# A change to a kernel

A Trainium2 kernel in raw Bass. Each change is traced through the code before it is run; then its result is given, and at the end why.

## The inputs

From the reference program:

~~~python
kernel_name = 'mk_recurrent_d2_jaxref_r8_dbd1b8'
~~~

The reference program's inputs, by name, type and shape:

~~~text
L0_attn_hidden_states: float32 [8, 256, 256]
L0_attn_wq: float32 [256, 256]
L0_attn_bq: float32 [256]
L0_attn_wk: float32 [256, 256]
L0_attn_bk: float32 [256]
L0_attn_wv: float32 [256, 256]
L0_attn_bv: float32 [256]
L0_attn_wo: float32 [256, 256]
L0_attn_bo: float32 [256]
L0_ffn_Wr: float32 [8, 256]
L0_ffn_Wg: float32 [8, 176, 256]
L0_ffn_Wu: float32 [8, 176, 256]
L0_ffn_Wd: float32 [8, 256, 176]
L0_ffn_Wsg: float32 [352, 256]
L0_ffn_Wsu: float32 [352, 256]
L0_ffn_Wsd: float32 [256, 352]
L1_attn_Wq: float32 [2048, 256]
L1_attn_Wk: float32 [2048, 256]
L1_attn_Wv: float32 [2048, 256]
L1_attn_Wg: float32 [2048, 256]
L1_attn_Wo: float32 [256, 2048]
L1_attn_Ws1: float32 [16, 256]
L1_attn_Ws2: float32 [1024, 16]
L1_attn_bs2: float32 [1024]
L1_attn_g_norm_weight: float32 [128]
L1_ffn_rg_w: float32 [16, 256]
L1_ffn_ru_w: float32 [16, 256]
L1_ffn_extra_scale: float32 [16]
L1_ffn_extra_bias: float32 [16]
L1_ffn_Wg: float32 [16, 176, 256]
L1_ffn_Wu: float32 [16, 176, 256]
L1_ffn_Wd: float32 [16, 256, 176]
L1_ffn_Sg: float32 [352, 256]
L1_ffn_Su: float32 [352, 256]
L1_ffn_Sd: float32 [256, 352]
~~~

## The kernel

This version passes the check below. Parts that the changes do not touch are left out, as marked.

~~~python
from contextlib import ExitStack
import numpy as np
import concourse.bass as bass
from concourse import mybir
F32 = mybir.dt.float32
BF16 = mybir.dt.bfloat16
F32R = mybir.dt.float32r
ALU = mybir.AluOpType
ACT = mybir.ActivationFunctionType
AX = mybir.AxisListType
P = 128
BATCH, SEQ, D = 8, 256, 256
# ... lines 13 to 16 left out
TURNS = TOK // CH
# ... lines 18 to 23 left out
PAIRS = NH0 // 2
SLOTS = 2 * PAIRS
BLK = 3 * P
RING = 4
LAG, BACK = 3, 2
FIRST = 16, 18
ALL = TURNS * SLOTS
# ... lines 31 to 36 left out
NH1, DK, M = 16, 128, 64
# ... lines 38 to 42 left out
PAIR1 = NH1 // 2
# ... lines 44 to 55 left out
RINGT = 4
# ... lines 57 to 60 left out
W1O = NH1 * HW
WCOLS = W1O + NH1 * D
W0V = W1O
W0S = W0F
assert W0V + HPQ * CT * D <= WCOLS and W0F + E0 * EW <= (NH1 - 2) * HW and E1 * EW <= WCOLS
def w1_head(h):
    return (NH1 - 1 - h) * HW
class Count:
    def __init__(self, sem, per, base=0):
        self.sem, self.per, self.base = sem, per, base
    def at(self, turn, n):
        return turn * self.per + (self.base + n)
def build(nc, A, out, phases=3):
    with ExitStack() as ctx:
# ... lines 75 to 78 left out
        def count(name, per):
            return Count(sem(name), per)
        ps = ctx.enter_context(nc.psum_tensor("ps", [P, 8, 512], F32))
# ... lines 82 to 97 left out
        keep_a = sb("keep_a", [P, BLK])
        keep_w = sb("keep_w", [P, BLK])
        causal = weights[:, W0S + NH1 * M:W0S + NH1 * M + P]
        s1w = sb("s1w", [P, KC, RS])
        tri_r, ones_r = sb("tri_r", [P, P], F32R), sb("ones_r", [P, P], F32R)
        s1_split, s2_split = sb("s1_split", [RS, SEQ], F32R), sb("s2_split", [RS, NH1 * M], F32R)
# ... lines 104 to 141 left out
        class Norm:
            def __init__(self, loop, tiles, banks, shared=False, all_xn=None):
# ... lines 144 to 147 left out
                self.stats_done = count(loop + "_stats_done", tiles)
                self.mean_done = count(loop + "_mean_done", tiles)
                self.var_done = count(loop + "_var_done", 1)
                self.rstd_done = count(loop + "_rstd_done", 1)
                self.xn_ready = count(loop + "_xn_ready", tiles)
                self.xn_turned = count(loop + "_xn_turned", KC)
                self.xT_ready = count(loop + "_xT_ready", KC)
# ... lines 155 to 184 left out
                for kc in range(KC):
                    self.pe_turn(pe, t, kc)
            def pe_turn(self, pe, t, kc, banks=None):
                if kc == 0:
                    pe.wait_ge(self.xn_ready.sem, self.xn_ready.at(t, self.T))
                for c in range(self.T):
                    last = pe.transpose((banks or self.banks)[kc][:, c * P:(c + 1) * P], self.xn_of(t, c)[:, kc * P:(kc + 1) * P], ident[:, :])
                last.then_inc(self.xn_turned.sem, 1)
            def act_all(self, act, t):
                for kc in range(KC):
                    self.act_copy(act, t, kc)
            def act_copy(self, act, t, kc, banks=None):
                act.wait_ge(self.xn_turned.sem, self.xn_turned.at(t, KC if self.shared and not banks else kc + 1))
                act.copy(self.xT[:, kc, :], (banks or self.banks)[kc]).then_inc(self.xT_ready.sem, 1)
        eps_row, eps_dk, zeros = minus_half[:, 16:32], minus_half[:, 32:32 + ST * 2], minus_half[:, 48:49]
        stack = part(0, RINGQ, 2, SEQ)
        halves = part(RINGQ * 2 * SEQ, 2, 2, CH)
        FULL_AT = RINGQ * 2 * SEQ + 4 * CH
        full = work[:, FULL_AT:FULL_AT + 2 * CH].rearrange("p (a n) -> p a n", a=2)
        assert FULL_AT + 2 * CH <= SPLIT1
        used["attention"] = SPLIT1
        oT0 = carve("attention", KC, CH)
        prob = carve("attention", RING, 2, BLK)
        probT = carve("attention", RINGT, 2, BLK)
        inv_wide = carve("attention", ST * NH0, HD0)
        nmax = carve("attention", RING, ST, 2)
        total = carve("attention", 2, ST, NH0)
        inv0 = carve("attention", ST * NH0)
        BLOCKS_AT = SPLIT1 + 2 * 512 + 32
        assert BLOCKS_AT >= SPLIT1 + KC * CH
        used["blocks"] = BLOCKS_AT
        NORM0_WORDS = KC * CH + CT * 10
        xb = carve("blocks", RINGX, D)
        yb = carve("blocks", RINGY, D)
        xbT = carve("blocks", 2, 2 * D)
        out_thb = carve("blocks", 2, D)
        h_pad = carve("blocks", 2, HCOLS)
        hbT = carve("blocks", 2, HCOLS)
        th_b = carve("blocks", 2, FS0)
        used["stay"] = max(used["attention"] + NORM0_WORDS, used["blocks"])
        XN_AT = used["stay"]
        XN = carve("stay", TILES, D)
        norm0 = Norm("attention", CT, [ps[:, kc, :] for kc in range(KC)], all_xn=XN)
        assert used["attention"] <= XN_AT
        S = work[:, S_AT:LEFT].rearrange("p (c d) -> p c d", c=TILES)
        v0 = weights[:, W0V:W0V + HPQ * CT * D].rearrange("p (j c d) -> p j c d", j=HPQ, c=CT)
        bias_wide = oT0[:, :, 0:P]
        xn_late, xT_late = S[:, 2:2 + TILES - LATE, :], S[:, 8:10, :]
        yk = xb.rearrange("p (a k) d -> p a k d", a=2)
        zb = yb
        HEADS2 = 2 * SLOTS
        proj_done, full_ready = count("proj_done", PROJ), count("full_ready", PROJ)
        upper_ready, lower_ready = count("upper_ready", PROJ), count("lower_ready", PROJ)
        halves_written = [sem(f"halves_written{n}") for n in range(2)]
        stack_loaded = [sem(f"stack_loaded{n}") for n in range(RINGQ)]
        v_done, v_ready = count("v_done", 2), count("v_ready", 2 * HPQ)
        scores_done = count("scores_done", HEADS2)
# ... lines 242 to 248 stand in the diff
        s0_done, s0_ready = count("s0_done", 2), count("s0_ready", 2)
        lg0_done, lg0_copied = count("logits0_done", 1), count("logits0_copied", 1)
        bias_done0, bias_ready0 = sem("out_bias_done"), sem("out_bias_ready")
        xg_zeroed, s_zeroed = sem("xg_zeroed"), sem("s_zeroed")
        class Route:
            def __init__(self, name, experts, top, blocks, words, lower, loop, keep, before=None):
                self.E, self.top, self.NB, self.words, self.lower = experts, top, blocks, words, lower
                def signal(what, done):
                    return Count(before.signals[what].sem, 0, done) if before else Count(sem("route_" + what), 0)
                names = "shifted", "exp_done", "mask_ready", "ranked", "rank_read", "slots_ready", "blocks_ready", "scattered"
                self.signals = {n: signal(n, 16 * TILES * K0 if n == "scattered" else 1) for n in names}
                (self.shifted, self.exp_done, self.mask_ready, self.ranked, self.rank_read, self.slots_ready,
                 self.blocks_ready, self.scattered) = self.signals.values()
                self.step_sem, self.steps = (before.step_sem, before.steps) if before else (sem("route_step"), [0])
                E = experts
                self.logits = carve(loop, TILES, E if top == K0 else 2 * E)
                self.probs = carve(loop, TILES, E)
                self.left, self.hot = carve(loop, TILES, E), carve(loop, TILES, E)
                self.raised = carve(loop, TILES, E) if top == K1 else None
                at = used[loop]
                self.sel = carve(loop, top, TILES, E)
                self.mask_b = carve(loop, TILES + 1, E, dt=BF16)
                self.pos = carve(loop, TILES + 1, E)
                used[loop] = max(used[loop], at + blocks * E)
                self.cube = work[:, at:at + blocks * E].rearrange("p (b e) -> p b e", e=E)
                self.best, self.first = carve(loop, TILES), carve(loop, TILES)
                self.at = carve(loop, top, TILES)
                self.count = carve(loop, E)
                self.blocks, self.start, self.end = carve(loop, E), carve(loop, E), carve(loop, E)
                self.owner = carve(loop, blocks)
                self.coef = carve(keep, top, TILES)
                self.index = carve(keep, top, TILES, dt=mybir.dt.int32)
                self.expert = carve(keep, blocks, dt=mybir.dt.int32)
            def step(self, eng, ins):
                self.steps[0] += 1
                ins.then_inc(self.step_sem, 1)
                eng.wait_ge(self.step_sem, self.steps[0])
            def row(self, ap):
                return ap.unsqueeze(2).broadcast_to([P, TILES, self.E])
            def dve_shift(self, dve, scores, out):
                self.step(dve, dve.tensor_reduce(self.best, scores, AX.X, ALU.max))
                dve.tensor_tensor(out, scores, self.row(self.best), ALU.subtract).then_inc(self.shifted.sem, 1)
            def act_exp(self, act, shifted, scale=1.0):
                act.wait_ge(self.shifted.sem, self.shifted.at(0, 1))
                act.activation(self.hot, shifted, ACT.Exp, scale=scale).then_inc(self.exp_done.sem, 1)
            def act_gate(self, act, done):
                act.activation(self.hot, self.logits[:, :, 0:self.E], ACT.Tanh, scale=0.5).then_inc(done, 1)
            def dve_gated(self, dve, done):
                E = self.E
                dve.wait_ge(done, 1)
                self.step(dve, dve.scalar_tensor_tensor(self.left, self.hot, 1.0, self.logits[:, :, 0:E], ALU.add, ALU.mult))
                self.step(dve, dve.tensor_tensor(self.left, self.left, self.logits[:, :, E:2 * E], ALU.mult))
            def dve_score(self, dve):
                self.step(dve, dve.scalar_tensor_tensor(self.left, self.left, -1.0, self.left, ALU.mult, ALU.max))
                self.dve_shift(dve, self.left, self.probs)
            def dve_softmax(self, dve):
                self.dve_total(dve)
# ... lines 306 to 361 left out
            def dve_counts(self, dve):
                self.step(dve, dve.tensor_scalar(self.count, self.pos[:, TILES, :], 1.0 / P, (P - 1) / (2.0 * P),
                                                 ALU.mult, ALU.add))
                self.step(dve, dve.tensor_scalar(self.end, self.count, 8388608.0, None, ALU.add))
# ... lines 366 to 428 left out
        def pair_of(g):
            t, s = divmod(g, SLOTS)
# ... lines 431 to 443 left out
        def pe_attention0(pe):
# ... lines 445 to 506 left out
                        pe.wait_ge(full_ready.sem, full_ready.at(t + 1, 3))
                        heads(t + 1, 3, 6)
            def upper_bank(t, s):
                if t == 0:
                    if s == 0:
                        logits(7)
                    if s == 4:
                        pe.wait_ge(lg0_copied.sem, lg0_copied.at(0, 1))
                        bias_row()
                else:
                    if s == 6:
                        turn_inverse(t - 1, 1)
                    if s == 8:
                        project(t - 1, 1)
                if s == 10 and t < TURNS:
                    if t:
                        pe.wait_ge(s0_ready.sem, s0_ready.at(t - 1, 2))
                    else:
                        pe.wait_ge(bias_ready0, 2)
                    values(1)
                if t < TURNS - 1:
                    routed = t == TURNS - 2
                    if s == 12:
                        pe.wait_ge(v_ready.sem, v_ready.at(t, 2 * HPQ))
                        norm0.pe_turn(pe, t + 1, 0, [rows7, rows7])
                    if s == 14:
                        pe.wait_ge(norm0.xT_ready.sem, norm0.xT_ready.at(t + 1, 1))
                        norm0.pe_turn(pe, t + 1, 1, [rows7, rows7])
                    if s == 16 and routed:
                        pe.wait_ge(norm0.xT_ready.sem, norm0.xT_ready.at(t + 1, 2))
                        logits(7)
                    if s == FIRST[routed]:
                        pe.wait_ge(norm0.xT_ready.sem, norm0.xT_ready.at(t + 1, 2))
                        if routed:
                            pe.wait_ge(lg0_copied.sem, lg0_copied.at(t + 1, 1))
                        heads(t + 1, 0, 7)
                    if s == FIRST[routed] + 2:
                        pe.wait_ge(full_ready.sem, full_ready.at(t + 1, 1))
                        heads(t + 1, 1, 7)
            def scores(g):
                _, _, _, _, rows = pair_of(g)
                n = g // 2
                if g % 2 == 0:
                    pe.wait_ge(stack_loaded[n % RINGQ], 16 * (n // RINGQ + 1))
                if g >= 2:
                    pe.wait_ge(exp_done.sem, exp_done.at(0, 2 * g - 2))
                heads = [(2 * (g % 2) + hh, stack[32 * r:32 * r + 32, n % RINGQ, 0, :], stack[32 * r:32 * r + 32, n % RINGQ, 1, :])
                         for hh, r in enumerate(rows)]
                for bank, q, k in heads:
                    pe.matmul(ps[:, bank, 0:SEQ], q[:, P:SEQ], k[:, 0:SEQ], start=True, stop=True)
                for bank, q, k in heads:
                    pe.matmul(ps[:, bank, SEQ:BLK], q[:, 0:P], k[:, 0:P], start=False, stop=True,
                              skip_group_check=True)
                for bank, q, k in heads:
                    pe.matmul(ps[:, bank, P:BLK], ident_b[:, :], causal_b[:, :], start=False, stop=True,
                              skip_group_check=True).then_inc(scores_done.sem, 1)
            def turn(g, hh):
                pe.wait_ge(exp_done.sem, exp_done.at(0, 2 * g + hh + 1))
# ... lines 565 to 571 stand in the diff
                last.then_inc(prob_turned.sem, 1)
            def pv(g):
                t, bb, mt, j, _ = pair_of(g)
                if g % PAIRS == 0:
                    pe.wait_ge(v_ready.sem, v_ready.at(t, HPQ * (bb + 1)))
                    if bb == 1 and t < TURNS - 1:
                        pe.wait_ge(full_ready.sem, full_ready.at(t + 1, 2))
                    if bb == 0 and 0 < t < TURNS - 1:
                        pe.wait_ge(lg0_copied.sem, lg0_copied.at(t, 1))
# ... lines 581 to 587 stand in the diff
                              pT[:, 0:SEQ], start=j == 0, stop=False, skip_group_check=True)
                for r, pT in four:
                    pe.matmul(ps[r:r + 32, 6 + bb, at + P:at + SEQ], v0[:, j, ST * bb + 1, mt * P + r:mt * P + r + 32],
                              pT[:, SEQ:BLK], start=False, stop=j == HPQ - 1,
                              skip_group_check=True).then_inc(pv_done.sem, 1)
            pe.wait_ge(norm0.xT_ready.sem, norm0.xT_ready.at(0, KC))
            for n in range(PROJ):
                heads(0, n, 2 + n)
            values(0)
            pe.wait_ge(consts_loaded, NCONST)
            pe.wait_ge(bias_done, 5)
            for g in range(ALL + 9):
                t, s = divmod(g, SLOTS)
                if g < ALL:
                    scores(g)
                lower_bank(t, s)
                upper_bank(t, s)
                for hh in range(2):
                    if LAG <= g < ALL + LAG:
# ... lines 607 to 612 stand in the diff
            act.wait_ge(proj_done.sem, proj_done.at(t, n + 1))
            if index >= 2:
                act.wait_ge(lower_ready.sem, lower_ready.at(0, index - 1))
            act.activation(full[:, n % 2, :], ps[:, bank, :], ACT.Identity, bias=(bqs, BK)[which][:, mt:mt + 1],
                           scale=(HD0 ** -0.5, 1.0)[which]).then_inc(full_ready.sem, 1)
        def act_attention0(act):
            def values(t, c):
                act.wait_ge(v_done.sem, v_done.at(t, c + 1))
                for j in range(HPQ):
                    four = slice(j * HD0, (j + 1) * HD0)
                    act.copy(v0[:, j, 2 * c:2 * c + 2, :].rearrange("p a (g w) -> p (a g) w", w=HPQ * HD0)[:, :, four],
                             ps[:, 6 + c, :].rearrange("p (a w) -> p a w", w=HPQ * HD0)[:, :, four]).then_inc(v_ready.sem, 1)
            def logits(turn, bank):
                act.wait_ge(lg0_done.sem, lg0_done.at(turn, 1))
                act.copy(route0.logits[:, turn * CT:(turn + 1) * CT, :].rearrange("p c e -> p (c e)"), ps[:, bank, 0:CT * E0])\
                   .then_inc(lg0_copied.sem, 1)
            def copy_out(t, bb):
                act.wait_ge(pv_done.sem, pv_done.at(t, NH0 * (bb + 1)))
                act.copy(oT0[:, :, bb * SEQ:(bb + 1) * SEQ], ps[:, 6 + bb, :].rearrange("p (k q) -> p k q", k=KC))\
                   .then_inc(o_copied.sem, 1)
            def beside(t, s):
                if t < TURNS - 1 and s == 0:
                    logits(t, 6 if t else 7)
                if t and s == 4:
                    copy_out(t - 1, 1)
                if t == TURNS:
                    return
                if s == 10:
                    values(t, 1)
                if t < TURNS - 1:
                    routed = t == TURNS - 2
                    if s in (12, 14):
                        norm0.act_copy(act, t + 1, (s - 12) // 2, [ps[:, 7, :]] * KC)
                    if s == 16 and routed:
                        logits(t + 1, 7)
                    if s == 18 and routed:
                        route0.act_exp(act, route0.left)
                    if s in (FIRST[routed], FIRST[routed] + 2):
                        act_heads(act, t + 1, (s - FIRST[routed]) // 2, 7)
                    if s == 26:
                        values(t + 1, 0)
                    if s in (28, 30):
                        act_heads(act, t + 1, 2 + (s - 28) // 2, 6)
                if s == 20:
                    copy_out(t, 0)
            def exponentials(g):
                bb = g // PAIRS % 2
                if g >= RING:
                    act.wait_ge(prob_turned.sem, prob_turned.at(0, 2 * (g - RING) + 2))
                act.wait_ge(max_ready.sem, max_ready.at(0, 2 * g + 2))
                for hh in range(2):
                    h = head_of(g, hh)
                    pr, sc = prob[:, g % RING, hh, :], ps[:, 2 * (g % 2) + hh, :]
                    act.activation(pr[:, 0:P], sc[:, SEQ:BLK], ACT.Exp, bias=nmax[:, g % RING, 0, hh:hh + 1],
                                   accum_out=total[:, bb, 0, h:h + 1])
                    act.activation(pr[:, P:BLK], sc[:, 0:SEQ], ACT.Exp, bias=nmax[:, g % RING, 1, hh:hh + 1],
                                   accum_out=total[:, bb, 1, h:h + 1]).then_inc(exp_done.sem, 1)
            values(0, 0)
# ... lines 671 to 684 stand in the diff
                dve.wait_ge(inv_ready.sem, inv_ready.at(t, bb + 1))
                dve.tensor_copy(inv_wide, inv0.unsqueeze(2).broadcast_to([P, ST * NH0, HD0]))\
                   .then_inc(wide_ready.sem, 1)
            def normalise(t, bb):
                dve.wait_ge(inv_turned.sem, inv_turned.at(t, bb + 1))
                seq = oT0[:, :, bb * SEQ:(bb + 1) * SEQ]
                dve.tensor_tensor(seq, seq,
                                  ps[:, 6 + bb, :].rearrange("p (k q) -> p k q", k=KC), ALU.mult).then_inc(o_ready.sem, 1)
            def keep_out(t, bb):
                at = t * CT + ST * bb
                if at == ZB:
                    dve.wait_ge(xg_zeroed, 16 * ZERO_PARTS)
                dve.wait_ge(s0_done.sem, s0_done.at(t, bb + 1))
                dve.tensor_tensor(S[:, at:at + ST, :], ps[:, 6 + bb, :].rearrange("p (c d) -> p c d", c=ST),
                                  out_bias[:, :].unsqueeze(1).broadcast_to([P, ST, D]), ALU.add).then_inc(s0_ready.sem, 1)
            def beside(t, s):
                def x_next(c, n):
                    return x_res[:, (t + 1) * CT + c:(t + 1) * CT + c + n, :]
                if t == 0 and s == 4:
                    dve.wait_ge(bias_done0, 1)
                    dve.tensor_tensor(out_bias[:, :], ps[:, 7, D:2 * D], out_bias[:, :], ALU.add).then_inc(bias_ready0, 1)
                if t:
                    if s == 2:
                        inverse(t - 1, 1)
                    if s == 6:
                        normalise(t - 1, 1)
                    if s == 8:
                        keep_out(t - 1, 1)
                if t < TURNS:
                    if s == 18:
                        inverse(t, 0)
                    if s == 22:
                        normalise(t, 0)
                    if s == 24:
                        keep_out(t, 0)
                if t < TURNS - 1:
                    if s == 3:
                        if t == 0:
                            dve.wait_ge(x_loaded, 16)
                        norm0.dve_stats(dve, t + 1, x_next)
                    if s == 7:
                        norm0.dve_scale(dve, t + 1, x_next)
                if t == TURNS - 2:
                    if s == 17:
                        dve.wait_ge(lg0_copied.sem, lg0_copied.at(t + 1, 1))
                        route0.dve_shift(dve, route0.logits, route0.left)
                    if s == 19:
                        route0.dve_softmax(dve)
                    if s == 21:
                        route0.dve_best(dve, 0)
                    if s == 23:
                        route0.dve_choose(dve, 0)
                        route0.dve_strike(dve, 0)
                    if s == 26:
                        route0.dve_best(dve, 1)
                    if s == 28:
                        route0.dve_choose(dve, 1)
                        route0.dve_strike(dve, 1)
                    if s == 30:
                        route0.dve_mask(dve)
                if t == TURNS - 1:
                    if s == 2:
                        route0.dve_slots_of(dve, 6)
                    if s == 4:
                        route0.dve_owners(dve)
            def largest(g):
                sc = ps[:, 2 * (g % 2):2 * (g % 2) + 2, :]
                dve.wait_ge(scores_done.sem, scores_done.at(0, 2 * g + 2))
                dve.tensor_reduce(nmax[:, g % RING, 0, :], sc[:, :, SEQ:BLK], AX.X, ALU.max, negate=True)\
                   .then_inc(max_ready.sem, 1)
                dve.tensor_reduce(nmax[:, g % RING, 1, :], sc[:, :, 0:SEQ], AX.X, ALU.max, negate=True)\
                   .then_inc(max_ready.sem, 1)
            for g in range(ALL + 9):
# ... lines 758 to 764 stand in the diff
            def expert_of(b):
                if b == 0:
                    pe.wait_ge(route0.blocks_ready.sem, route0.blocks_ready.at(0, 1))
                offset[b] = pe.value_load(route0.expert[0:1, b:b + 1], min_val=0, max_val=(E0 - 1) * EW)
            def turn_x(n):
                m = n - NB0 - BEHIND
                if n < NB0:
                    pe.wait_ge(xb_loaded[n % RINGX], 16 * (n // RINGX + 1))
                if n >= 2:
                    pe.wait_ge(x_copied, n - 1)
                if m >= 2:
                    pe.wait_ge(lg1_copied, m - 1)
                if n < UNITS:
                    src = xb[:, n % RINGX, :] if n < NB0 else XN[:, n - NB0, :]
                    for kc in range(KC):
                        last = pe.transpose(ps[:, n % 2, kc * P:(kc + 1) * P], src[:, kc * P:(kc + 1) * P], ident[:, :])
                if m >= 0:
                    pe.wait_ge(xn1_ready, m + 1)
                    for kc in range(KC):
                        last = pe.transpose(ps[:, n % 2, D + kc * P:D + (kc + 1) * P], XN[:, m, kc * P:(kc + 1) * P], ident[:, :])
                last.then_inc(x_turned, 1)
            def logits1(n):
                if n < NB0 + BEHIND:
                    return
                pe.wait_ge(x_copied, n + 1)
                for kc in range(KC):
                    last = pe.matmul(ps[:, n % 2, 0:2 * E1], xbT[:, n % 2, D + kc * P:D + (kc + 1) * P], router1[:, kc, :],
                                     start=kc == 0, stop=kc == KC - 1)
                last.then_inc(lg1_done, 1)
            def gate_up(b):
                pe.wait_ge(x_copied, b + 1)
                if b >= 2:
                    pe.wait_ge(h_ready, b - 1)
                for kc in range(KC):
                    last = pe.matmul(ps[:, 2 + b % 2, 0:GUW], xbT[:, b % 2, kc * P:(kc + 1) * P],
                                     experts0[:, bass.ds(offset[b] + kc * GUW, GUW)], start=kc == 0, stop=kc == KC - 1)
                last.then_inc(gu_done, 1)
            def turn_h(n, chunks):
                pe.wait_ge(h_ready, n + 1)
                if n >= 2:
                    pe.wait_ge(hT_copied, n - 1)
                for f in range(chunks):
                    last = pe.transpose(ps[:, 4 + n % 2, f * P:(f + 1) * P], h_pad[:, n % 2, f * P:(f + 1) * P], ident[:, :])
                last.then_inc(h_turned, 1)
            def down(b):
                pe.wait_ge(hT_copied, b + 1)
                if b >= 2:
                    pe.wait_ge(y_copied, b - 1)
                at = KC * GUW
                pe.matmul(ps[:, 6 + b % 2, 0:D], hbT[:, b % 2, 0:P], experts0[:, bass.ds(offset[b] + at, D)],
                          start=True, stop=False)
                pe.matmul(ps[:, 6 + b % 2, 0:D], hbT[:, b % 2, P:2 * P], experts0[:, bass.ds(offset[b] + (at + D), D)],
                          start=False, stop=True).then_inc(y_done, 1)
            def shared_gate_up(n):
                pe.wait_ge(x_copied, n + 1)
                pe.wait_ge(h_ready, n)
                for which in range(2):
# ... lines 822 to 900 left out
        def act_blocks0(act):
            def copy_x(n):
# ... lines 903 to 908 left out
                act.copy(xbT[:, n % 2, part], ps[:, n % 2, part]).then_inc(x_copied, 1)
# ... lines 910 to 915 left out
            def copy_y(b):
# ... lines 917 to 919 left out
                act.copy(yb[:, b % RINGY, :], ps[:, 6 + b % 2, 0:D]).then_inc(y_copied, 1)
            def copy_h(n):
                act.wait_ge(h_turned, n + 1)
                act.wait_ge(y_done, n - 1)
                act.copy(hbT[:, n % 2, :], ps[:, 4 + n % 2, 0:HCOLS]).then_inc(hT_copied, 1)
# ... lines 925 to 954 left out
        def act_late(act, m):
# ... lines 956 to 958 left out
            act.copy(xT_late[:, m % 2, :], ps[:, 6 + m % 2, 0:D]).then_inc(x_copied, 1)
# ... lines 960 to 1079 left out
                        .then_inc(yk_loaded[c % 2], 16)
            pool.wait_ge(s0_ready.sem, s0_ready.at(TURNS - 1, 2))
            for c in range(TILES):
                if c == TILES - 3:
                    norm1.pool_all(pool, 0)
                if c >= 4:
                    norm_pow(c - 4)
                fetch(c)
                if c >= 3:
                    mix(c - 3)
            norm_pow(TILES - 4)
            mix(TILES - 3)
            norm_pow(TILES - 3)
            pool_slots(pool, 0, "tokens")
            mix(TILES - 2)
            norm_pow(TILES - 2)
            mix(TILES - 1)
            pool_slots(pool, 0, "sums")
            norm_pow(TILES - 1)
            pool_slots(pool, 0, "open")
        norm1 = Norm("slots", ST, [ps[:, 2, kc * SEQ:(kc + 1) * SEQ] for kc in range(KC)], shared=True)
        assert used["slots"] <= BLOCKS_AT
        aT = carve("slots", 2, BLK)
        w2T = carve("slots", 2, BLK)
        okz = carve("slots", ST, 2, M)
        oks = okp = okz
        qe = carve("slots", ST, P)
        qeT = carve("slots", SEQ)
        ogT = carve("slots", 2, SEQ)
        okmax, oksum, rs, ssq, ms, rstd1, comb = (carve("slots", ST, 2) for _ in range(7))
        og = carve("slots", 2, ST, DK)
        xs = carve("slots", RINGS, D)
        s_clip = carve("slots", 2 * SEQ)
        es_both = carve("slots", 2, 2 * SEQ)
        es = es_both[:, :, 0:SEQ].rearrange("p b (c n) -> p b c n", c=ST)
        esT = es_both[:, :, SEQ:2 * SEQ]
        enz = carve("slots", 2, ST, P)
        raw = carve("slots", 2, 2, SEQ)
        rot_s = carve("slots", 2, 2, SEQ)
        qk = carve("slots", 4, 2, SEQ)
        v1 = carve("slots", 4, ST, DK)
        gate = carve("slots", 4, ST, DK)
        assert used["slots"] <= S_AT - 256
        used["keep1"], room["keep1"] = S_AT - 256, S_AT
        route1 = Route("layer1", E1, K1, NB1, EW, lower1, "route1", "keep1", route0)
        xg1 = nc.dram_tensor("xg1", (NB1 * P, D), F32, kind="Internal").ap()
        yg1 = nc.dram_tensor("yg1", (NB1 * P, D), F32, kind="Internal").ap()
        xn1 = nc.dram_tensor("xn1", (TOK, D), F32, kind="Internal").ap()
        xn1_stored = sem("xn1_stored")
        xs_loaded = [sem(f"xs_loaded{n}") for n in range(RINGS)]
        xs_scattered = [sem(f"xs_scattered{n}") for n in range(RINGS)]
        squares = og
        def after_stack_loaded(n, per):
            return Count(stack_loaded[n], per, 16 * len(range(n, TURNS * STACKS, RINGQ)))
        def after_halves_written(n, per):
            return Count(halves_written[n], per, 16 * 4 * TURNS * PROJ // 2)
        s1_done, s_done, cum_done = count("s1_done", 1), count("s_done", PAIR1), count("cum_done", PAIR1)
        qk_done, vg_done, a_done, ok_done = after_stack_loaded(0, NH1), count("vg_done", NH1), after_stack_loaded(1, NH1), count("ok_done", PAIR1)
# ... lines 1138 to 1144 stand in the diff
        aT_ready, w2T_ready, rot_s_ready = count("aT_ready", NH1), count("w2T_ready", NH1), count("rot_s_ready", NH1)
        ok_step, oks_ready, sum_step, rs_ready = count("ok_step", 2 * PAIR1), count("oks_ready", PAIR1), count("sum_step", PAIR1), count("rs_ready", PAIR1)
        gate_ready, og_ready = count("gate_ready", NH1), count("og_ready", PAIR1)
        rot_c_ready, qk_ready, qe_ready = count("rot_c_ready", NH1), count("qk_ready", NH1), count("qe_ready", PAIR1)
        es_lower, x1_upper, x1_lower = count("es_lower", PAIR1), count("x1_upper", 1), count("x1_lower", 1)
        vg_upper, vg_lower_even, vg_lower_odd = count("vg_upper", NH1), count("vg_lower_even", PAIR1), count("vg_lower_odd", PAIR1)
        rms_step, comb_ready = count("rms_step", 2 * PAIR1), count("comb_ready", PAIR1)
        LAST = PAIR1 - 1
        TERMS = ((0, 0), (1, 0), (0, 1))
        def w1(h, at, n):
            at += w1_head(h % NH1)
            return weights[:, at:at + n]
        SEQ_END = BATCH - 1
        RANK_BANK = 5
        RANK_PAIR = 4
        SCATTER_FROM = 2
        def steps(pp, part):
            stays = part != "last"
            return stays or pp < LAST - 1, stays or pp < LAST, pp >= 0 and (stays or pp <= LAST), pp >= 1
        def slots_over(eng):
            eng.wait_ge(s1_kept.sem, s1_kept.at(SEQ_END, 1))
        def pe_slots(pe, t, part, beside=False):
            xT = norm1.xT
            def slot_rank(turn, bank=0):
                pe.wait_ge(norm1.xT_ready.sem, norm1.xT_ready.at(turn, KC))
                for kc in range(KC):
                    last = pe.matmul(ps[0:RS, bank, 0:SEQ], s1w[:, kc, :], xT[:, kc, :], start=kc == 0, stop=kc == KC - 1)
                last.then_inc(s1_done.sem, 1)
            def slot_scores(pp):
                if pp % PAIR1 == 0:
                    pe.wait_ge(s1_ready.sem, s1_ready.at(t, pp // PAIR1 + 1))
                if pp:
                    pe.wait_ge(enz_ready.sem, enz_ready.at(t, pp))
                heads = s2_split[:, pp % PAIR1 * P:(pp % PAIR1 + 1) * P]
                for c in range(ST):
                    pe.matmul(ps[:, 0, c * P:(c + 1) * P], s1_split[:, c * P:(c + 1) * P], heads, start=True, stop=True)
                pe.matmul(ps[:, 0, SEQ:2 * SEQ], heads, s1_split[:, :], start=True, stop=True).then_inc(s_done.sem, 1)
            def running_sum(pp):
                pe.wait_ge(es_lower.sem, es_lower.at(t, pp + 1))
                for n in range(2):
                    pe.matmul(ps[:, 0, SEQ:2 * SEQ], tri_r[:, :], es_split[:, n, :], start=n == 0, stop=False,
                              skip_group_check=True)
                for n in range(2):
                    last = pe.matmul(ps[:, 0, SEQ + P:2 * SEQ], ones_r[:, :], es_split[:, n, 0:P], start=False, stop=n == 1,
                                     skip_group_check=True)
                last.then_inc(cum_done.sem, 1)
            def queries_keys(h):
                if h % NH1 == 0:
                    pe.wait_ge(norm1.xT_ready.sem, norm1.xT_ready.at(t, KC * (h // NH1 + 1)))
                if h % 2 == 0:
                    pe.wait_ge(w1_loaded[h // 2 % PAIR1], 16)
                if h:
                    pe.wait_ge(rot_s_ready.sem, rot_s_ready.at(t, h))
                for which in range(2):
                    for kc in range(KC):
                        last = pe.matmul(ps[:, 2, which * SEQ:(which + 1) * SEQ], w1(h, (which * KC + kc) * P, P),
                                         xT[:, kc, :], start=kc == 0, stop=kc == KC - 1)
                last.then_inc(qk_done.sem, 1)
# ... lines 1203 to 1216 left out
            def causal_blocks(bank, key, query, done):
                pe.matmul(ps[:, bank, 0:SEQ], key[:, 0:P], query[:, 0:SEQ], start=True, stop=True)
                pe.matmul(ps[:, bank, SEQ:BLK], key[:, P:SEQ], query[:, P:SEQ], start=True, stop=True)\
                  .then_inc(done.sem, 1)
            def over_keys(outs, left, rhs):
                pe.matmul(outs[0], left[:, 0:P], rhs[0], start=True, stop=True)
                pe.matmul(outs[1], left[:, P:SEQ], rhs[0], start=True, stop=False)
                return pe.matmul(outs[1], left[:, SEQ:BLK], rhs[1], start=False, stop=True)
            def scores1(pp):
# ... lines 1226 to 1229 left out
                for keys, queries, at in ((slice(0, P), slice(0, SEQ), slice(0, SEQ)),
                                          (slice(P, SEQ), slice(P, SEQ), slice(SEQ, BLK))):
# ... lines 1232 to 1238 left out
            def slots_read(pp):
                for hh in range(2):
                    h = 2 * pp + hh
                    pe.wait_ge(aT_ready.sem, aT_ready.at(t, h + 1))
                    last = over_keys([ps[:, 4 + hh, BLK + c * M:BLK + (c + 1) * M] for c in range(ST)], aT[:, hh, :],
# ... lines 1244 to 1266 left out
            def project(pp):
# ... lines 1268 to 1271 left out
                for hh in range(2):
                    h = 2 * pp + hh
                    for c in range(ST):
                        last = pe.matmul(ps[:, 7, c * D:(c + 1) * D], ogT[:, hh, c * P:(c + 1) * P],
                                         weights[:, W1O + h * D:W1O + (h + 1) * D], start=h == 0 and c == 0,
                                         stop=h == NH1 - 1, skip_group_check=True)
# ... lines 1278 to 1281 left out
            def pair(pp):
# ... lines 1283 to 1319 left out
                if pp == LAST - 1 and part != "last":
                    pe.wait_ge(rot_s_ready.sem, rot_s_ready.at(t, NH1))
# ... lines 1322 to 1345 left out
        def act_slots(act, t, part, beside=False):
            def slot_rank(turn, bank=0):
                act.wait_ge(s1_done.sem, s1_done.at(turn, 1))
                for g in range(2):
                    act.copy(s1_split[g * RG:g * RG + R1, :], ps[g * RG:g * RG + R1, bank, 0:SEQ])
                act.copy(s1_split[2 * RG:RS, :], ps[2 * RG:RS, bank, 0:SEQ]).then_inc(s1_upper.sem, 1)
# ... lines 1352 to 1355 left out
            def upper_x(turn):
                act.wait_ge(norm1.xT_ready.sem, norm1.xT_ready.at(turn, KC))
                act.copy(x1_split[:, 0, :, :], norm1.xT).then_inc(x1_upper.sem, 1)
            def upper_vg(n):
                act.wait_ge(w1_loaded[n % PAIR1], 16)
                for hh in range(2):
                    act.copy(w_vg[:, n % 2, 0, :, hh * 2 * DK:(hh + 1) * 2 * DK],
                             w1(2 * n + hh, 2 * KC * DK, 2 * KC * DK).rearrange("p (k w) -> p k w", k=KC))\
                       .then_inc(vg_upper.sem, 1)
            def copy_qk(h):
                act.wait_ge(qk_done.sem, qk_done.at(t, h + 1))
                act.copy(raw[:, h % 2, :, :].rearrange("p a b -> p (a b)"), ps[:, 2, :]).then_inc(raw_ready.sem, 1)
            def gates(n, c):
# ... lines 1369 to 1371 left out
                act.copy(v1[:, a:a + 2, c, :], vg[:, :, 0, :])
                if n >= 2 and c == 0:
                    act.wait_ge(og_ready.sem, og_ready.at(t, n - 1))
                act.activation(gate[:, a:a + 2, c, :], vg[:, :, 1, :], ACT.Tanh, scale=0.5).then_inc(gate_tanh.sem, 1)
# ... lines 1376 to 1393 left out
            for pp in (0,) if part == "first" else range(1, PAIR1 + 1):
# ... lines 1395 to 1425 left out
                if now:
                    act.wait_ge(qe_turned.sem, qe_turned.at(t, pp + 1))
                    act.copy(qeT, ps[:, 1, 0:SEQ]).then_inc(qeT_ready.sem, 1)
# ... lines 1429 to 1441 left out
            act.copy(S[:, bass.ds(t * ST, ST), :], ps[:, 7, :].rearrange("p (c d) -> p c d", c=ST)).then_inc(s1_kept.sem, 1)
        def dve_slots(dve, t, x_next, part, beside=None):
            def rotate(h):
                dve.wait_ge(raw_ready.sem, raw_ready.at(t, h + 1))
                dve.tensor_tensor(rot_s[:, h % 2, ::-1, :], ps[:, 2, :].rearrange("p (a n) -> p a n", a=2),
                                  rope[:, 1:3, :], ALU.mult).then_inc(rot_s_ready.sem, 1)
            def gates(n, c):
                dve.wait_ge(gate_tanh.sem, gate_tanh.at(t, 2 * n + c + 1))
# ... lines 1450 to 1460 left out
            def keep(h, src_done, dst, mask, ready):
                dve.wait_ge(src_done.sem, src_done.at(t, h + 1))
                dve.tensor_tensor(dst[:, h % 2, :], ps[:, 4 + h % 2, 0:BLK], mask[:, :], ALU.mult).then_inc(ready.sem, 1)
# ... lines 1464 to 1505 left out
            for pp in (0,) if part == "first" else range(1, PAIR1 + 1):
# ... lines 1507 to 1517 left out
                if now:
                    dve.wait_ge(ok_done.sem, ok_done.at(t, pp + 1))
                    for hh in range(2):
                        last = dve.tensor_tensor(okz[:, :, hh, :], ps[:, 4 + hh, BLK:512].rearrange("p (c m) -> p c m", c=ST),
# ... lines 1522 to 1569 left out
        def pool_slots(pool, t, part, beside=None):
            def rotate(h):
                pool.wait_ge(raw_ready.sem, raw_ready.at(t, h + 1))
# ... lines 1573 to 1646 left out
        def again(sem, done):
            return Count(sem, 0, done)
# ... lines 1649 to 1739 left out
        def act_blocks1(act):
            def copy_x(n):
# ... lines 1742 to 1744 left out
                act.copy(xb4T[:, n % 2, :], ps[:, n % 2, 0:D]).then_inc(x4_copied.sem, 1)
# ... lines 1746 to 1751 left out
            def copy_y(b):
# ... lines 1753 to 1755 left out
                act.copy(y4[:, b % RINGY, :], ps[:, 6 + b % 2, 0:D]).then_inc(y4_copied.sem, 1)
            def copy_h(n):
                act.wait_ge(h4_turned.sem, h4_turned.at(0, n + 1))
                act.wait_ge(y4_done.sem, y4_done.at(0, n - 1))
                act.copy(h4T[:, n % 2, :], ps[:, 4 + n % 2, 0:HCOLS]).then_inc(h4T_copied.sem, 1)
# ... lines 1761 to 1859 left out
        const_loads = [(causal, "causal"), (router0, "router0"),
                       (lower0, "lower0"), (lower1, "lower1"), (router1, "router1"), (rope, "rope"),
                       (keep_a, "keep_a"), (keep_w, "keep_w"), (s1w, "s1w"),
                       (weights[0:RS, W0S:W0S + NH1 * M], "s2w")]
# ... lines 1864 to 1872 left out
        def _(sp):
# ... lines 1874 to 1948 left out
            sp.wait_ge(prob_turned.sem, prob_turned.at(TURNS - 1, HEADS2))
# ... lines 1950 to 1990 left out
            sp.wait_ge(vg_done.sem, vg_done.at(SEQ_END, NH1))
# ... lines 1992 to 2014 left out
        def _(pool):
# ... lines 2016 to 2024 left out
            pool.tensor_tensor(s2_split[rows, :], weights[rows, W0S:W0S + NH1 * M], s2_split[rows, :], ALU.subtract).then_inc(s2_lower, 1)
# ... lines 2026 to 2038 left out
            pool.wait_ge(pv_done.sem, pv_done.at(TURNS - 1, HEADS2))
            pool.wait_ge(prob_turned.sem, prob_turned.at(TURNS - 1, HEADS2))
# ... lines 2041 to 2056 left out
            pool.wait_ge(vg_done.sem, vg_done.at(SEQ_END, NH1))
# ... lines 2058 to 2138 left out
        def _(act):
# ... lines 2140 to 2149 left out
            act.copy(tri_r[:, :], keep_w[:, 0:P])
            act.copy(s2_split[:, :], weights[0:RS, W0S:W0S + NH1 * M]).then_inc(s2_upper, 1)
# ... lines 2152 to 2208 left out
def layout(i):
# ... lines 2210 to 2228 left out
    pad = np.zeros((RG - R1 - 1, NH1 * M), np.float32)
    c["s2w"] = np.concatenate([i["L1_attn_Ws2"].T, i["L1_attn_bs2"][None, :], pad] * 3, 0)
    c["extra_scale"], c["extra_bias"] = i["L1_ffn_extra_scale"], i["L1_ffn_extra_bias"]
    wq, wk, wv, wg = (i["L1_attn_" + n].T.reshape(KC, P, NH1, DK).transpose(2, 1, 0, 3) for n in ("Wq", "Wk", "Wv", "Wg"))
# ... lines 2233 to 2236 left out
    units = np.stack([halves(wq), halves(wk)], 1).reshape(NH1, P, 2 * KC * DK)
    heads = np.concatenate([units, vg.reshape(NH1, P, -1)], 2)
    c["w1"] = heads[::-1].transpose(1, 0, 2).reshape(P, -1)
    c["wo1"] = i["L1_attn_Wo"].T.reshape(NH1, DK, D).transpose(1, 0, 2).reshape(P, -1)
# ... lines 2241 to 2252 left out
~~~

## The check

Each version is built for the chip and then run in the instruction-level simulator with its race detector on. The run must end, and the outputs must be finite and agree with the reference within bounds. A version can fail by a data race, a semaphore race, a deadlock, NaN or inf, wrong values, a read of memory that it has not written, or a refusal by the build. The simulator fills memory that was never written with NaN and refuses most reads of bytes that still belong to an earlier tile.

## Change 1, to the kernel above

~~~diff
--- before.py
+++ after.py
@@ -242,7 +242,7 @@
         max_ready = count("max_ready", 2 * SLOTS)
         exp_done = count("exp_done", HEADS2)
         prob_turned = count("prob_turned", HEADS2)
-        probT_ready = count("probT_ready", HEADS2)
+        probT_ready = [count(f"probT_ready{n}", SLOTS) for n in range(2)]
         pv_done = count("pv_done", HEADS2)
         inv_ready, wide_ready, inv_turned = count("inv_ready", 2), count("wide_ready", 2), count("inv_turned", 2)
         o_copied, o_ready = count("o_copied", 2), count("o_ready", 2)
@@ -565,7 +565,7 @@
                 if g == 0 and hh == 0:
                     pe.wait_ge(full_ready.sem, full_ready.at(0, PROJ))
                 if g:
-                    pe.wait_ge(probT_ready.sem, probT_ready.at(0, 2 * g - 1 + hh))
+                    pe.wait_ge(probT_ready[hh].sem, probT_ready[hh].at(0, g))
                 for k in range(3):
                     last = pe.transpose(ps[:, 4 + hh, k * P:(k + 1) * P], prob[:, g % RING, hh, k * P:(k + 1) * P],
                                         ident[:, :])
@@ -581,7 +581,8 @@
                     if bb == 0 and t == TURNS - 1:
                         pe.wait_ge(route0.rank_read.sem, route0.rank_read.at(0, 1))
                 at = mt * SEQ
-                pe.wait_ge(probT_ready.sem, probT_ready.at(0, 2 * g + 4))
+                for hh in range(2):
+                    pe.wait_ge(probT_ready[hh].sem, probT_ready[hh].at(0, g + 2))
                 four = [(32 * r, probT[:, (g + n) % RINGT, hh, :]) for n in range(2) for hh, r in enumerate(pair_of(g + n)[4])]
                 for r, pT in four:
                     pe.matmul(ps[r:r + 32, 6 + bb, at:at + SEQ], v0[:, j, ST * bb, mt * P + r:mt * P + r + 32],
@@ -607,6 +608,13 @@
                         turn(g - LAG, hh)
                 if LAG < g <= ALL + LAG and (g - LAG) % 2 == 0:
                     pv(g - LAG - 2)
+        def copy_probs(copy, wait_ge, g, hh):
+            wait_ge(prob_turned.sem, prob_turned.at(0, 2 * g + hh + 1))
+            if g >= RINGT:
+                wait_ge(pv_done.sem, pv_done.at(0, 2 * (g - RINGT) + hh + 1))
+            copy(probT[:, g % RINGT, hh, :], ps[:, 4 + hh, 0:BLK]).then_inc(probT_ready[hh].sem, 1)
+        def by_scalar(g, hh):
+            return hh == 0 and g % 2 == 0
         def act_heads(act, t, n, bank):
             which, mt = n % 2, n // 2
             index = t * PROJ + n
@@ -671,14 +679,10 @@
             for g in range(ALL + 5):
                 if g < ALL:
                     exponentials(g)
+                if BACK <= g < ALL + BACK and by_scalar(g - BACK, 0):
+                    copy_probs(act.copy, act.wait_ge, g - BACK, 0)
                 beside(*divmod(g, SLOTS))
         def dve_attention0(dve):
-            def copy_probs(g):
-                for hh in range(2):
-                    dve.wait_ge(prob_turned.sem, prob_turned.at(0, 2 * g + hh + 1))
-                    if g >= RINGT:
-                        dve.wait_ge(pv_done.sem, pv_done.at(0, 2 * (g - RINGT) + hh + 1))
-                    dve.tensor_copy(probT[:, g % RINGT, hh, :], ps[:, 4 + hh, 0:BLK]).then_inc(probT_ready.sem, 1)
             def inverse(t, bb):
                 dve.wait_ge(exp_done.sem, exp_done.at(t, NH0 * (bb + 1)))
                 dve.reciprocal(inv0, total[:, bb, :, :].rearrange("p c h -> p (c h)")).then_inc(inv_ready.sem, 1)
@@ -758,7 +762,9 @@
                 if g < ALL:
                     largest(g)
                 if BACK <= g < ALL + BACK:
-                    copy_probs(g - BACK)
+                    for hh in range(2):
+                        if not by_scalar(g - BACK, hh):
+                            copy_probs(dve.tensor_copy, dve.wait_ge, g - BACK, hh)
                 beside(*divmod(g, SLOTS))
         def pe_blocks0(pe):
             offset = {}
@@ -1138,7 +1144,7 @@
         qe_turned, w2_done, o_done = count("qe_turned", PAIR1), after_stack_loaded(2, NH1), after_stack_loaded(3, NH1)
         og_turned, out1_done = after_halves_written(0, PAIR1), after_halves_written(1, PAIR1)
         s1_upper, es_ready = count("s1_upper", 1), count("es_ready", PAIR1)
-        raw_ready, gate_tanh = after_stack_loaded(4, NH1), count("gate_tanh", NH1)
+        raw_ready, gate_tanh = after_stack_loaded(4, NH1), Count(probT_ready[1].sem, NH1, ALL)
         okp_ready, qeT_ready, ssq_ready = count("okp_ready", PAIR1), count("qeT_ready", PAIR1), count("ssq_ready", NH1)
         ogT_ready, s1_kept = count("ogT_ready", PAIR1), count("s1_kept", 1)
         s1_ready, s_clipped, enz_ready = count("s1_ready", 1), count("s_clipped", PAIR1), count("enz_ready", PAIR1)
~~~

### Trace

1. The hunks, in order.
 - Hunk 1: `probT_ready` becomes a list of two Counts, one per `hh`, each with per = SLOTS.
 - Hunk 2: `turn(g, hh)` waits on `probT_ready[hh]` for g, where it waited for 2g - 1 + hh. Banks 4 and 5.
 - Hunk 3: `pv(g)` waits for g + 2 on both, where it waited for 2g + 4 on one. Reads the `probT` ring.
 - Hunk 4: a shared `copy_probs(copy, wait_ge, g, hh)`, and `by_scalar`, true for `hh == 0` and even g.
 - Hunk 5: ScalarE makes those copies between `exponentials(g)` and `beside`; the old VectorE function goes.
 - Hunk 6: VectorE makes the other copies.
 - Hunk 7: `gate_tanh` becomes `Count(probT_ready[1].sem, NH1, ALL)`.

2. Sizes. Slots run to at least s == 30, and `copy_out` waits for NH0 increments of `pv_done` per batch, two per pair. With 32-row groups holding HPQ heads each, the figures that fit are PAIRS = 16, SLOTS = 32, NH0 = 32, HEADS2 = 64, TURNS = 4, ALL = 128. RINGT is 4, BACK 2, LAG 3.

3. Hunk 2, counts. The old wait 2g - 1 + hh is met once copy (g-1, hh) is done. The new one, g on `probT_ready[hh]`, asks for copies 0..g-1 of that half. For g = 1, hh = 0, both mean copy (0,0); for g = 127, the new wait is 127, so copies 0..126. The bank `4 + hh` is free before PE writes it again. Nothing is lost.

4. Hunk 3, counts. `pv(g)` reads pairs g and g+1, so it needs copies 0..g+1 of each half, which is g + 2 on each. The last is `pv(126)`: 128 and 128, exactly the totals. Equal.

5. Can two engines incrementing `probT_ready[0]` make its value ambiguous? Even g comes from ScalarE, odd g from VectorE. Copy (g, 0) first does `wait_ge(prob_turned.sem, prob_turned.at(0, 2 * g + hh + 1))`, that is 2g + 1. That increment comes from `turn(g, 0)`, which waited for `probT_ready[0]` at g. Increment number g + 1 therefore cannot occur before g increments have landed, whichever engine made them. For g = 1: VectorE's copy waits for 3 on `prob_turned`, which PE gives only after ScalarE's copy 0. The chain is strict, so no semaphore race arises here. `probT_ready[1]` has VectorE alone during attention.

6. Does the ring still protect `probT`? Slot g % 4 of half 0 has a fixed writer, since g and g + 4 share parity. Copy (4, 0) waits for `pv_done` at 1, the first increment of `pv(0)`, whose list `four` begins with n = 0, hh = 0. The increment is on the second matmul loop, the last reader of that tile. Matmuls complete in program order by the Trainium skill's TensorE page. Copy (126, 0) waits for 245, given by `pv(122)`. Closed.

7. PSUM collisions. ScalarE reads bank 4 while VectorE reads bank 5 or, in `largest`, banks 0 to 3. The Trainium skill's PSUM page makes a clash a matter of one bank and quadrant at once. Could ScalarE and VectorE read bank 4 together at neighbouring g? VectorE's copy (g+1, 0) waits for `turn(g + 1, 0)`, which waits for ScalarE's copy (g, 0). PE's own rewrite of bank 4 is behind the same wait. ScalarE's other reads are in its own queue and in other banks. No overlap.

8. Operand legality. Source `ps[:, 4, 0:BLK]` is fp32, 384 columns in one bank; the destination is SBUF. ScalarE may read PSUM, and `act.copy` from `ps` to SBUF is used in `copy_out`. Copy is in every table set by the skill. Legal.

9. Deadlock. ScalarE at even iteration g now waits, before `beside`, for `turn(g - 2, 0)`, which PE issues in iteration g + 1. Question: does PE, up to that point, wait for ScalarE's `beside(g)`?
 - `scores(g + 1)` waits for `exp_done` at 2g, met by `exponentials(g - 1)`. The `stack_loaded` wait is only on even iterations, so not in g + 1.
 - `turn(g - 2, 0)` needs `exponentials(g - 2)` and copy (g-3, 0), which VectorE makes in its iteration g - 1, before its own `beside`.
 - `upper_bank` acts only on even s. At s = 12 it needs `values(t, 1)` from ScalarE's s = 10; at 14 the copy of s = 12; at `FIRST[routed]` the copy of 14 or logits of 16; two later, the heads of `FIRST[routed]`. Each is an even step two earlier.

10. The tightest printed wait is in `pv(16)` at PE iteration 21: it wants `full_ready.at(t + 1, 2)`, which for the routed turn comes from ScalarE's `beside` at s = 20. There ScalarE first waits for `prob_turned` of `turn(18, 0)`. PE issues both `turn(18, hh)` before `pv(16)` in that iteration, so ScalarE is released first, and then `act_heads` releases PE. `copy_out(t, 0)` at 20 needs `pv(14)`, iteration 19. Closed.

11. VectorE against ScalarE in the routed turn. ScalarE s = 18 waits in `act_exp` for `shifted`, made by VectorE's `beside` at 17, which needs logits from ScalarE at 16. ScalarE's copy (14, 0) at 16 needs PE iteration 17 and VectorE's copy (13, 0) at iteration 15. VectorE's copy (15, ·) at 17 needs PE iteration 18, which needs ScalarE's `beside(16)`. No cycle. Most of `lower_bank` is left out; its printed end waits for `full_ready.at(t + 1, 3)` before heads 3, in the same spacing as ScalarE's s = 28 and 30.

12. Ends of the loops. ScalarE runs to ALL + 5 = 133; copy (126, 0) is at g = 128 and needs PE iteration 129, within 137. VectorE makes (127, 0) at 129. First trip: g = 2 makes copy (0, 0) on ScalarE and (0, 1) on VectorE. Totals: 64 + 64 on half 0, 128 on half 1.

13. Hunk 7. `at(t, n)` is 16t + 128 + n. All 128 attention increments are VectorE's. The first slot gate waits for 129. ScalarE's Tanh increments depend on value and gate matmuls that PE issues after `pv(126)` has passed 128 on this semaphore, so neither can meet the other's waits. Two gates per pair over 8 pairs give 16 per turn, agreeing with NH1; the last value is 256. The semaphore count stays the same: one added, one dropped. Whether later code reuses `gate_tanh.sem` with a fixed count is in left-out lines.

14. Reuse after attention. Later writers of bank 4 and of the `probT` bytes come behind PE's last `pv`, which waited on both halves, or behind `pv_done.at(TURNS - 1, HEADS2)`. The ScalarE copies are included there.

15. Weighing. The riskiest new access is ScalarE's wait placed ahead of `beside`; the order of `turn` before `pv` and the two-slot spacing close it. The shared count on half 0 is closed by the wait in `turn`. The forecast is a pass, with the unseen `lower_bank` and later semaphore reuse as the remaining doubt.

Verdict before the run: it passes the check (chance of passing: 87 in 100).

### Result

The version passed the check. It also gave the right result on a Trainium2 chip.

## Why change 1 passed

A near version deadlocked:

~~~text
DeadlockException: Deadlock detected!
simulate(): machine quiescent with 34 timeline(s) still parked — deadlock:
  core 0 I-1064: parked on SemWait { wait: SyncWait { sync_type: semaphore, id: 111, ant_name: Some("attention_mean_done"), wait_mode: sem_ge_imm, wait_value: Some(8), wait_reg: None }, receive_overhead_ns: 35 }
  core 0 I-11490: parked on SemWait { wait: SyncWait { sync_type: semaphore, id: 134, ant_name: Some("probT_ready0"), wait_mode: sem_ge_imm, wait_value: Some(1), wait_reg: None }, receive_overhead_ns: 29 }
[cut]
~~~

From that version to this one:

~~~diff
--- before.py
+++ after.py
@@ -680,5 +680,5 @@
                 if g < ALL:
                     exponentials(g)
-                if LAG <= g < ALL + LAG and by_scalar(g - BACK, 0):
+                if BACK <= g < ALL + BACK and by_scalar(g - BACK, 0):
                     copy_probs(act.copy, act.wait_ge, g - BACK, 0)
                 beside(*divmod(g, SLOTS))
~~~

The easiest place to break is the split itself: each copy (g, hh) must be made exactly once, by ScalarE or VectorE. VectorE skips every pair for which `by_scalar` is true, so ScalarE's range must cover every such pair. `if BACK <= g < ALL + BACK and by_scalar(g - BACK, 0):` does that: at g = 2 ScalarE copies (0, 0), and at g = 128 it copies (126, 0), 64 copies in all.

The near version starts at LAG = 3. Its first even pair is 2, at g = 4, so (0, 0) is made by nobody. PE's `turn(1, 0)` needs `probT_ready[0]` at 1, and the message shows I-11490 parked on exactly `probT_ready0` with value 1. VectorE then likely stops in its iteration 3, before `norm0.dve_stats` for turn 1. That fits I-1064 waiting for `attention_mean_done` at 8, which is `at(1, 4)`. By the code, the far end would fail too: g = 130 asks for pair 128, whose `prob_turned` wait of 257 exceeds the 256 increments of attention (not run).

The wait before `beside` is also safe: `turn` comes before `pv` in a PE iteration, and the printed waits of `upper_bank` on ScalarE's `beside` reach back at least two steps. The rule, from the code, is that every wait needs its increment.

The trace in hindsight. The forecast was right. Step 12 decided it: "g = 2 makes copy (0, 0) on ScalarE" is what the near version loses; its range, g = 4 to 130, also holds 64 even steps, so the total alone would not show the loss. Steps 3 and 4 supply the counts that need it, and step 5 the strict chain that lets two engines share one semaphore.

Step 2 inferred its sizes from left-out lines; the message's 8 for `attention_mean_done` agrees with four tiles in a turn. Step 11 left `lower_bank` open and step 13 left later use of `gate_tanh.sem` open; the passing run shows no hang or semaphore race from either. The last step ranked the wait's position above the copy range, though the near version broke on the range.

To carry over. When a loop's work is split between two engines by a predicate, list the first and last item each engine takes and check that the two ranges together make every item once, before checking the order of waits.
